# A change to a kernel

A Trainium2 kernel in raw Bass for eight cores. Each change is traced through the code before it is run; then its result is given, and at the end why.

## The inputs

From the reference program:

~~~python
kernel_name = 'mk_flamingo_gated_d4_seqx_r8_5a6b1c'
~~~

The reference program's inputs, by name, type and shape, before any split over the cores:

~~~text
x: float32 [8, 56, 256]
ctx_2048: float32 [8, 1500, 256]
mask_BxS2_ik0: int32 [8, 1500]
mask_BxS2_bf1: bool [8, 1500]
g_xattn: float32 [4]
g_ffn: float32 [4]
L0_xattn_Wq: float32 [256, 256]
L0_xattn_bq: float32 [256]
L0_xattn_Wk: float32 [256, 256]
L0_xattn_bk: float32 [256]
L0_xattn_Wv: float32 [256, 256]
L0_xattn_bv: float32 [256]
L0_xattn_Wo: float32 [256, 256]
L0_xattn_bo: float32 [256]
L0_xattn_ln_gamma: float32 [256]
L0_xattn_ln_beta: float32 [256]
L0_xattn_residual_scale: float32 []
L0_ffn_w_gate_router: float32 [8, 256]
L0_ffn_w_gate_proj: float32 [8, 96, 256]
L0_ffn_w_up_proj: float32 [8, 96, 256]
L0_ffn_w_down_proj: float32 [8, 256, 96]
L1_xattn_Wq: float32 [256, 256]
L1_xattn_Wk: float32 [256, 64]
L1_xattn_Wv: float32 [256, 64]
L1_xattn_Wo: float32 [256, 256]
L1_ffn_gate_w: float32 [32, 256]
L1_ffn_Wg: float32 [32, 96, 256]
L1_ffn_Wu: float32 [32, 96, 256]
L1_ffn_Wd: float32 [32, 256, 96]
L2_xattn_Wq: float32 [256, 256]
L2_xattn_Wg: float32 [256, 256]
L2_xattn_bg: float32 [256]
L2_xattn_Wkv: float32 [512, 256]
L2_xattn_Wo: float32 [256, 256]
L2_ffn_W_router: float32 [256, 8]
L2_ffn_We_gate: float32 [8, 256, 176]
L2_ffn_We_up: float32 [8, 256, 176]
L2_ffn_We_down: float32 [8, 176, 256]
L2_ffn_Ws_gate: float32 [256, 352]
L2_ffn_Ws_up: float32 [256, 352]
L2_ffn_Ws_down: float32 [352, 256]
L3_xattn_Wq: float32 [256, 256]
L3_xattn_bq: float32 [256]
L3_xattn_Wkv: float32 [256, 512]
L3_xattn_bkv: float32 [512]
L3_xattn_Wp: float32 [256, 256]
L3_xattn_bp: float32 [256]
L3_ffn_wa: float32 [256, 16]
L3_ffn_rg: float32 [16, 256, 128]
L3_ffn_rgb: float32 [16, 128]
L3_ffn_rw1: float32 [16, 256, 128]
L3_ffn_rb1: float32 [16, 128]
L3_ffn_rw2: float32 [16, 128, 256]
L3_ffn_rb2: float32 [16, 256]
L3_ffn_sg: float32 [2, 256, 128]
L3_ffn_sgb: float32 [2, 128]
L3_ffn_sw1: float32 [2, 256, 128]
L3_ffn_sb1: float32 [2, 128]
L3_ffn_sw2: float32 [2, 128, 256]
L3_ffn_sb2: float32 [2, 256]
~~~

## The kernel

This version passes the check below. Parts that the changes do not touch are left out, as marked.

~~~python
import math
import numpy as np
import concourse.bass as bass
from concourse import mybir
from contextlib import ExitStack
FP32 = mybir.dt.float32
BF16 = mybir.dt.bfloat16
U32 = mybir.dt.uint32
# ... lines 9 to 14 stand in the diff
X_AXIS = mybir.AxisListType.X
XY_AXES = mybir.AxisListType.XY
N_CORES = 8
B, S, D = 8, 56, 256
TP = 64
P2 = 2 * TP
T = 1500
KP, KN = 125, 12
KC = 500
H, HD = 16, 16
# ... lines 25 to 28 left out
def wait(engine, semaphore, value):
    if value > 0:
        engine.wait_ge(semaphore, value)
# ... lines 32 to 36 left out
    def sb(self, name, shape, dt=FP32):
        return (self.region or self.kept).enter_context(self.nc.sbuf_tensor(name, shape, dt))
    def sem(self, name):
        return self.kept.enter_context(self.nc.semaphore(name))
# ... lines 41 to 54 left out
    def sb(self, name, shape, dt=FP32):
        return self.stack.enter_context(self.P.nc.sbuf_tensor(f"{self.name}_{name}", shape, dt))
    def free(self):
        self.stack.close()
class Setup:
    def __init__(self, P):
        self.P = P
        P.x, P.xn = P.sb("x", [P2, D]), P.sb("xn", [P2, D])
        P.xnT = P.sb("xnT", [128, KT, P2])
        P.norm_stats, P.norm_mean_var = P.sb("norm_stats", [P2, 6]), P.sb("norm_mean_var", [P2, 2])
        P.norm_var_eps, P.norm_sd, P.norm_rstd = P.sb("norm_var_eps", [P2, 1]), P.sb("norm_sd", [P2, 1]), P.sb("norm_rstd", [P2, 1])
# ... lines 66 to 78 left out
    def sync(self, sp):
        P = self.P
        sp.dma_start(P.ctxT[:], P.dram["own_ctxT"].rearrange("(c p) t -> p c t", p=128)).then_inc(P.ctx_loaded, 16)
        sp.dma_start(P.x[:], P.dram["x"]).then_inc(P.x_loaded, 16)
        sp.dma_start(P.ident[:], P.dram["ident"]).then_inc(P.consts_loaded, 16)
        sp.dma_start(self.raw[:], P.dram["raw_gates"]).then_inc(P.consts_loaded, 16)
        sp.dma_start(P.consts[:], P.dram["consts"]).then_inc(P.consts_loaded, 16)
        sp.dma_start(P.pair_sum[:], P.dram["pair_sum"]).then_inc(P.consts_loaded, 16)
# ... lines 87 to 99 left out
class Norm:
    def __init__(self, P, stage, bridge=(0, 0, None)):
        self.P, self.n, self.bridge = P, stage + 1, bridge
        self.turned = [P.ps[:, 7 - c, 0:P2] for c in range(KT)]
# ... lines 104 to 123 left out
    def copy(self, act):
        P, nc, n = self.P, self.P.nc, self.n
        act.wait_ge(P.norm_turned, n)
        nc.scalar.activation(P.xnT[:, 1, :], self.turned[1], ACT.Copy).then_inc(P.xnT_ready, 1)
    def tensor(self, pe):
        self.turn(pe)
        self.P.keep_busy(self.bridge[1], self.bridge[2])
        pe.wait_ge(self.P.xnT_ready, 2 * self.n)
    def turn(self, pe):
        P, nc, n = self.P, self.P.nc, self.n
        pe.wait_ge(P.consts_loaded, 4 * 16)
        P.keep_busy(self.bridge[0], self.bridge[2])
        pe.wait_ge(P.norm_xn, n)
        for c in range(KT):
            last = nc.tensor.transpose(self.turned[c], P.xn[:, c * 128:(c + 1) * 128], P.ident[:])
        last.then_inc(P.norm_turned, 1)
class Weights:
    SHARED, EARLY_RING, LATE_RING = 4, 9, 7
    W_IN, W_DOWN = 2 * KT * 256, 2 * D
    def __init__(self, P, early_pairs):
        self.P, self.early_pairs = P, early_pairs
        P.weights = self
# ... lines 146 to 150 left out
        sb = self.P.sb
# ... lines 152 to 154 left out
    def allocate_late(self, keys, x3):
        shaped = lambda w_in, w_down: (w_in.rearrange("p (t c n) -> p t c n", t=2, c=KT), w_down.rearrange("p (t d) -> p t d", t=2))
        self.keys, self.x3 = keys, x3
        self.late.append(shaped(keys.wkv[:].rearrange("p c n -> p (c n)"), keys.bkv[:]))
        for r in range(2):
            at, end = r * (self.W_IN + self.W_DOWN), (r + 1) * (self.W_IN + self.W_DOWN)
            self.late.append(shaped(x3.early_free[:, at:at + self.W_IN], x3.early_free[:, at + self.W_IN:end]))
    def buffers(self, g):
        r, _ = self.place(g)
        return (self.early if g < self.early_pairs else self.late)[r]
    def place(self, g):
        if g < self.early_pairs:
# ... lines 167 to 175 stand in the diff
            if g >= self.early_pairs:
                through = max(self.early_pairs, g - self.LATE_RING + 1)
                if r == self.SHARED:
                    sp.wait_ge(self.keys.row_ready, 1)
                elif r == self.SHARED + 1:
                    sp.wait_ge(self.x3.score_done, self.x3.EARLY_FREE)
            wait(sp, P.up_done, through)
            wait(sp, P.down_done, through)
            w_in, w_down = self.buffers(g)
            sp.dma_start(w_in[:, :, :, 0:2 * F], P.dram[f"f{ffn.k}_w_in"][i]).then_inc(P.w_loaded[r], 16)
            sp.dma_start(w_down[0:F], P.dram[f"f{ffn.k}_w_down"][i]).then_inc(P.w_loaded[r], 16)
class Ffn:
    UP_BANKS, LEAD = (0, 1, 7, 5), 2
    UP_RING = len(UP_BANKS)
    def __init__(self, P, k, first, E, n, F, routing, per, biased=False):
# ... lines 191 to 194 left out
        sb = lambda name, shape, dt=FP32: P.sb(f"f{k}_{name}", shape, dt)
# ... lines 196 to 200 left out
        if k == 0:
            P.ffn_loaded = P.sem("ffn_loaded")
            P.router_done, P.logits_ready, P.exp_ready = P.sem("router_done"), P.sem("logits_ready"), P.sem("exp_ready")
            P.act_done, P.h_done, P.turn_done, P.hT_done = P.sem("act_done"), P.sem("h_done"), P.sem("turn_done"), P.sem("hT_done")
            P.acc_ready, P.comb_done = P.sem("acc_ready"), P.sem("comb_done")
            P.wT_wanted, P.wT_done, P.wT_ready = P.sem("wT_wanted"), P.sem("wT_done"), P.sem("wT_ready")
        if k == 0:
            P.act_g, P.h, P.hT, P.acc = P.sb("act_g", [P2, 2, 128]), P.sb("h", [P2, 2, 128]), P.sb("hT", [128, 2, P2]), P.sb("acc", [P2, D])
            P.route = P.sb("route", [P2, 4, 32])
            P.top, P.top_at, P.top_at_f = P.sb("top", [P2, 8]), P.sb("top_at", [P2, 8], U32), P.sb("top_at_f", [P2, 8])
            P.share, P.row_sums = P.sb("share", [P2, 2]), P.sb("row_sums", [P2, 3])
            P.w_blk, P.w_pair, P.w_blkT = P.sb("w_blk", [P2, 32]), P.sb("w_pair", [P2, 16]), P.sb("w_blkT", [32, P2])
# ... lines 213 to 218 left out
        self.turn_ps = [P.ps[0:F, 2 + b, 0:P2] for b in range(2)]
        self.acc_ps, self.comb_ps = P.ps[:, 4, 0:D], P.ps[:, 5, 0:D]
        self.logits_ps, self.wT_ps = P.ps[:, 6, 0:E], P.ps[0:n, 6, 128:128 + P2]
# ... lines 222 to 227 left out
    def tensor(self, pe):
# ... lines 229 to 236 left out
        def up(i):
            g = self.first + i
            r, lap = P.weights.place(g)
            w_in, _ = P.weights.buffers(g)
            pe.wait_ge(P.w_loaded[r], 32 * lap)
            wait(pe, P.h_done, g - self.UP_RING + 1)
# ... lines 243 to 252 left out
        def turn(i):
            g = self.first + i
            pe.wait_ge(P.h_done, g + 1)
            wait(pe, P.hT_done, g - 1)
            nc.tensor.transpose(self.turn_ps[i % 2], self.h[:, i % 2, :], P.ident[:]).then_inc(P.turn_done, 1)
        def down(i):
            g = self.first + i
            pe.wait_ge(P.hT_done, g + 1)
            _, w_down = P.weights.buffers(g)
# ... lines 262 to 280 left out
    def scalar(self, act):
# ... lines 282 to 285 left out
        if self.routing == "softmax_of_top":
            nc.scalar.activation(self.share[:, 1:2], self.share[:, 0:1], ACT.Exp).then_inc(P.exp_ready, 1)
        elif self.routing == "sigmoid":
            nc.scalar.activation(self.probs[:], self.logits[:], ACT.Sigmoid).then_inc(P.exp_ready, 1)
        else:
            nc.scalar.activation(self.probs[:], self.logits[:], ACT.Exp).then_inc(P.exp_ready, 1)
        P.load_table(gate_function)
        def gate(i):
            g = self.first + i
            act.wait_ge(P.up_done, g + 1)
            wait(act, P.h_done, g - 1)
            nc.scalar.activation(self.act_g[:, i % 2, :], self.up_ps[i % self.UP_RING][:, 0:F], gate_function).then_inc(P.act_done, 1)
        def take(i):
            g = self.first + i
            act.wait_ge(P.turn_done, g + 1)
            wait(act, P.down_done, g - 1)
            nc.scalar.activation(self.hT[:, i % 2, :], self.turn_ps[i % 2], ACT.Copy).then_inc(P.hT_done, 1)
# ... lines 303 to 307 left out
    def vector(self, dve):
# ... lines 309 to 311 left out
        for i in range(self.n // 2):
            g = self.first + i
            dve.wait_ge(P.act_done, g + 1)
            wait(dve, P.turn_done, g - 1)
# ... lines 316 to 329 left out
    def route(self, dve):
# ... lines 331 to 379 left out
        by_copy = self.w_blk[:].rearrange("p (i t) -> p i t", t=2)
# ... lines 381 to 400 left out
class Xattn0:
    HH, HQ, VW, NB, RING = 8, 4, 32, 4, 3
    def __init__(self, P):
        self.P = P
        self.norm = Norm(P, 0)
        sb, sem = lambda name, *a: P.sb("x0_" + name, *a), lambda name: P.sem("x0_" + name)
# ... lines 407 to 415 left out
        self.score_done, self.clip_done, self.exp_done, self.pv_done = sem("score_done"), sem("clip_done"), sem("exp_done"), sem("pv_done")
        self.num_done, self.den_done, self.taken, self.o_done = sem("num_done"), sem("den_done"), sem("taken"), sem("o_done")
        self.var_ready, self.std_ready = sem("var_ready"), sem("std_ready")
        self.score_ps = [P.ps[:, 3 + 2 * p:5 + 2 * p, :] for p in range(2)]
        self.out_ps = P.ps[:, 7, :]
# ... lines 421 to 446 left out
        last = u - self.RING
# ... lines 448 to 451 left out
    def tensor(self, pe, next_layer):
# ... lines 453 to 473 left out
        def scores(n):
            wait(pe, self.clip_done, n - 1)
# ... lines 476 to 480 left out
            last.then_inc(self.score_done, 1)
        def weigh(n):
            pe.wait_ge(self.exp_done, n + 1)
            for head in range(H):
                g, k = head % self.NB, head // self.NB
                h, r, a = head // self.HH, head // self.HQ % 2, head % self.HQ
                last = nc.tensor.matmul(self.out_ps[self.VW * g:self.VW * (g + 1), k * S:(k + 1) * S], self.v[:, n, head, :],
                                        self.probs[n % 2][:, r, h * self.HQ + a, :], start=(n == 0), stop=(n == KN - 1),
                                        skip_group_check=True)
            last.then_inc(self.pv_done, 1)
# ... lines 491 to 528 left out
    def scalar(self, act, next_layer):
# ... lines 530 to 539 left out
        for h in range(2):
            act.wait_ge(self.q_done, h + 1)
            nc.scalar.activation(self.qT[:, h, :], self.score_ps[h][:, 0, 0:S], ACT.Identity, bias=self.bq[:, h:h + 1]).then_inc(self.q_ready, 1)
        act.wait_ge(self.scale_ready, 1)
        for n in range(KN):
            act.wait_ge(self.clip_done, n + 1)
            wait(act, self.pv_done, n - 1)
            nc.scalar.activation(self.probs[n % 2][:], self.clipped[n % 2][:], ACT.Exp, bias=self.ebias[:, n:n + 1],
                                 scale=self.escale[:, n:n + 1]).then_inc(self.exp_done, 1)
# ... lines 549 to 554 left out
    def vector(self, dve, next_layer):
# ... lines 556 to 570 left out
        for n in range(KN):
            dve.wait_ge(self.score_done, n + 1)
            wait(dve, self.exp_done, n - 1)
            nc.vector.tensor_scalar(self.clipped[n % 2][:].rearrange("p h a q -> p h (a q)"), self.score_ps[n % 2][0:KP, :, 0:self.HH * S], -200.0, 200.0,
                                    ALU.max, ALU.min).then_inc(self.clip_done, 1)
        dve.wait_ge(self.pv_done, KN)
        nc.vector.tensor_copy(self.num[:], self.out_ps[:, 0:self.NB * S]).then_inc(self.num_done, 1)
# ... lines 578 to 584 left out
        nc.vector.tensor_tensor(self.oT[:, :, 0:S], self.num[:].rearrange("p (k q) -> p k q", q=S),
                                self.unit[:].rearrange("p (k q) -> p k q", q=S), ALU.mult).then_inc(self.taken, 1)
# ... lines 587 to 599 left out
class Xattn1:
    G, HG, GD, VW, MASKED, HIDDEN = 4, 4, 64, 32, -2.0 ** 100, -80.0
    PAIRS = 8
# ... lines 603 to 605 left out
    def __init__(self, P):
        self.P = P
        self.norm = Norm(P, 2)
        sb, sem = lambda name, *a: P.sb("x1_" + name, *a), lambda name: P.sem("x1_" + name)
# ... lines 610 to 620 left out
        self.score_done, self.exp_done, self.pv_done = sem("score_done"), sem("exp_done"), sem("pv_done")
        self.num_done, self.den_done, self.out_taken, self.o_done = sem("num_done"), sem("den_done"), sem("out_taken"), sem("o_done")
        self.shift_ps, self.out_ps, self.den_ps = P.ps[:, 6, 0:2 * P2], P.ps[:, 7, 0:self.WQ], P.ps[:, 7, 256:256 + self.WQ]
# ... lines 624 to 642 left out
    def project(self, pe, c3):
# ... lines 644 to 647 left out
        keys = slice(c3 * KC, (c3 + 1) * KC)
        for c in range(KT):
            nc.tensor.matmul(P.ps[:, 1 + c3, 0:KC], self.wk[:, c, :], P.ctxT[:, c, keys], start=(c == 0), stop=False)
        nc.tensor.matmul(P.ps[:, 1 + c3, 0:KC], self.k_pick[:], self.k_rows[:, keys], start=False, stop=True).then_inc(self.proj_done, 1)
    def take_projection(self, act, c3):
        P, nc = self.P, self.P.nc
        act.wait_ge(self.proj_done, c3 + 1)
        nc.scalar.activation(self.kx[:, c3 * KC:(c3 + 1) * KC], P.ps[:, 1 + c3, 0:KC], ACT.Copy).then_inc(self.proj_taken, 1)
# ... lines 656 to 677 left out
    def tensor(self, pe):
# ... lines 679 to 686 left out
        for u in range(2 * self.THIRDS * self.G):
            g, c3, t = u % self.G, u // self.G % self.THIRDS, u // self.G // self.THIRDS
            rows = slice(g * 32, (g + 1) * 32)
            if u % 2 == 0:
                wait(pe, self.max_done, u // 2 - 3)
            nc.tensor.matmul(self.bank(u), self.qx[rows, t * P2:(t + 1) * P2], self.kx[rows, c3 * KC:(c3 + 1) * KC], start=True, stop=True).then_inc(self.first_done, 1)
# ... lines 693 to 698 left out
        def scores(u):
            n, half = divmod(u, 2)
            wait(pe, self.exp_done, u - 2)
# ... lines 702 to 706 left out
            last.then_inc(self.score_done, 1)
        def weigh(n):
            pe.wait_ge(self.exp_done, 2 * n + 2)
            for g in range(self.G):
                last = nc.tensor.matmul(self.out_ps[self.VW * g:self.VW * (g + 1), :], self.v[:, n, g, :], self.probs[n % 2][:, g, :],
                                        start=(n == 0), stop=(n == KN - 1), skip_group_check=True)
            last.then_inc(self.pv_done, 1)
# ... lines 714 to 729 left out
    def scalar(self, act):
# ... lines 731 to 733 left out
        for u in range(2 * KN):
            n, half = divmod(u, 2)
            act.wait_ge(self.score_done, u + 1)
            wait(act, self.pv_done, n - 1)
            nc.scalar.activation(self.probs[n % 2][:, 2 * half:2 * half + 2, :], P.ps[0:KP, 2 * (u % 3):2 * (u % 3) + 2, 0:self.WQ], ACT.Exp,
                                 bias=self.ebias[:, n:n + 1], scale=self.escale[:, n:n + 1]).then_inc(self.exp_done, 1)
    def vector(self, dve):
# ... lines 741 to 756 left out
        dve.wait_ge(self.pv_done, KN)
        nc.vector.tensor_copy(self.num[:], self.out_ps).then_inc(self.num_done, 1)
# ... lines 759 to 764 left out
class Xattn2:
    RING = 3
    N_LOADS = 6
    def __init__(self, P):
        self.P = P
        self.norm = Norm(P, 4)
        sb, sem = lambda name, *a: P.sb("x2_" + name, *a), lambda name: P.sem("x2_" + name)
# ... lines 772 to 775 left out
        self.kv_done, self.low_done, self.relu_done, self.exp_done = (sem(n) for n in ("kv_done", "low_done", "relu_done", "exp_done"))
# ... lines 777 to 781 left out
        self.out_ps = P.ps[:, 5, 0:4 * TP].rearrange("p (h w t) -> p h w t", h=2, w=2)
# ... lines 783 to 797 left out
    def tensor(self, pe):
# ... lines 799 to 801 left out
        def project(n):
            wait(pe, self.v_done, n - 1)
            wait(pe, self.low_done, n - 1)
# ... lines 805 to 817 left out
        for bank, weights, done in ((self.q_ps, self.wq, self.q_done), (self.gate_ps, self.wg, self.gate_done)):
# ... lines 819 to 839 left out
    def scalar(self, act):
# ... lines 841 to 844 left out
        nc.scalar.activation(self.eq[:], self.lq[:], ACT.Exp).then_inc(self.q_exp, 1)
        for n in range(KN):
            r = n % self.RING
            act.wait_ge(self.kv_done, n + 1)
            wait(act, self.fk_done, n - 2)
            nc.scalar.activation(self.pos[r][:], self.k_ps[n % 2], ACT.Relu).then_inc(self.relu_done, 1)
            act.wait_ge(self.low_done, n + 1)
            nc.scalar.activation(self.ek[r][:], self.low[r][:], ACT.Exp).then_inc(self.exp_done, 1)
# ... lines 853 to 857 left out
    def vector(self, dve):
# ... lines 859 to 867 left out
        def features(n):
            r = n % self.RING
            dve.wait_ge(self.relu_done, n + 1)
            dve.wait_ge(self.exp_done, n + 1)
            wait(dve, self.sum_done, n - 2)
            nc.vector.tensor_tensor(self.fk[r][:], self.pos[r][:], self.ek[r][:], ALU.add).then_inc(self.fk_done, 1)
        for n in range(KN):
            r = n % self.RING
            dve.wait_ge(self.kv_done, n + 1)
            wait(dve, self.sum_done, n - 2)
            nc.vector.tensor_copy(self.vx[r][:, :, 0:128], self.v_ps[n % 2].rearrange("p (h d) -> p h d", h=2)).then_inc(self.v_done, 1)
            wait(dve, self.exp_done, n - 2)
# ... lines 880 to 898 left out
class Queries3:
    PAIRS = H // 2
# ... lines 901 to 905 left out
        sb, sem = lambda name, *a: P.sb("q3_" + name, *a), lambda name: P.sem("q3_" + name)
# ... lines 907 to 912 left out
        sb = lambda name, *a: P.sb("q3_" + name, *a)
# ... lines 914 to 929 left out
    def turn(self, pe):
        P, nc = self.P, self.P.nc
        pe.wait_ge(self.parts_done, 1)
        pe.wait_ge(P.ident16_ready, 1)
        turned = self.turn_ps.rearrange("p (n t) -> p n t", t=TP)
        for p in range(self.PAIRS):
            for t in range(2):
                last = nc.tensor.transpose(turned[:, 2 * p + t, :], self.q_parts[:, p].rearrange("p x d -> p (x d)"), P.ident16[0:TP, 0:TP])
        last.then_inc(self.turned, 1)
# ... lines 939 to 956 left out
    def spread(self, dve):
        P, nc = self.P, self.P.nc
        dve.wait_ge(self.turned, 1)
        nc.vector.tensor_tensor(self.qS[:], self.turn_ps.rearrange("p (n t) -> p n t", t=P2),
                                self.pair_mask[:].unsqueeze(1).broadcast_to([self.ROWS, self.PAIRS, P2]), ALU.mult).then_inc(self.qS_ready, 1)
class Keys3:
    TILES = 6
    SLABS = B * KN // TILES
    ROWS = TILES * KP
    PAIRS = B * KN // 2
# ... lines 967 to 969 left out
    def __init__(self, P, queries):
        self.P, self.queries = P, queries
        sb, sem = lambda name, *a: P.sb("k3_" + name, *a), lambda name: P.sem("k3_" + name)
        self.wkv, self.bkv = sb("wkv", [128, KT, 2 * D]), sb("bkv", [128, 2 * D])
        self.v_scale = sb("v_scale", [128, 2])
        self.row = sb("row", [KP, D])
# ... lines 976 to 980 left out
        self.turn_done, self.part0_done, self.rest_done = sem("turn_done"), sem("part0_done"), sem("rest_done")
# ... lines 982 to 997 left out
        self.steps = [w[:].bitcast(BF16) for w in self.whole]
# ... lines 999 to 1009 left out
    def sync(self, sp, first_keys):
        def load(s):
            r = s % self.CTX_RING
            wait(sp, self.kv_done, self.TILES * (s - self.CTX_RING + 1))
            sp.dma_start(self.ctx[r][:], self.P.dram["all_ctxT"][s].rearrange("p (c t) -> p c t", c=KT)).then_inc(self.ctx_in[r], 16)
        def store(s):
            for x, done in enumerate((self.part0_done, self.part1_done, self.part2_done)):
                sp.wait_ge(done, 2 * s + 2)
                sp.dma_start(self.kT_dram[x, :, s * self.ROWS:(s + 1) * self.ROWS].rearrange("(h p) t -> p h t", p=128),
                             self.part[x][:].rearrange("p h a n -> p h (a n)")).then_inc(self.stored[x], 16)
        sp.wait_ge(self.P.x_done, 6)
        for s in range(self.CTX_RING):
            load(s)
        for s in range(self.SLABS):
            if s >= 1 and s + self.CTX_RING - 1 < self.SLABS:
                load(s + self.CTX_RING - 1)
            if s >= self.LAG:
                store(s - self.LAG)
        for s in range(self.SLABS - self.LAG, self.SLABS - 1):
            store(s)
        first_keys(sp)
        store(self.SLABS - 1)
    def tensor(self, pe):
# ... lines 1033 to 1049 left out
        def turn(s, h):
            if h == 0:
                pe.wait_ge(self.khat_done, s + 1)
            wait(pe, self.part0_done, 2 * s + h)
            wait(pe, self.rest_done, 2 * s + h)
            for j in range(self.TILES):
                last = nc.tensor.transpose(self.turn_ps[:, j // 3, (j % 3) * KP:(j % 3 + 1) * KP],
                                           self.k[s % self.K_RING][:, j, h * 128:(h + 1) * 128], P.ident[0:KP, 0:KP])
            last.then_inc(self.turn_done, 1)
# ... lines 1059 to 1088 left out
    def scalar(self, act):
        P, nc = self.P, self.P.nc
        def seed(q):
            wait(act, self.kv_taken, q - self.PAIR_RING + 1)
            nc.scalar.activation(self.kv_ps[q % self.PAIR_RING], self.bkv[0:KP].unsqueeze(1).broadcast_to([KP, 2, 2 * D]), ACT.Copy).then_inc(self.seeded, 1)
        def take(q):
            s, i = divmod(q, self.TILES // 2)
            act.wait_ge(self.kv_done, 2 * q + 2)
            if i == 0:
                wait(act, self.turn_done, 2 * (s - self.K_RING + 1))
            nc.scalar.activation(self.k[s % self.K_RING][:, 2 * i:2 * i + 2, :], self.kv_ps[q % self.PAIR_RING][:, :, 0:D], ACT.Copy)
            nc.scalar.activation(self.v32[:, 2 * q:2 * q + 2, :], self.kv_ps[q % self.PAIR_RING][:, :, D:2 * D], ACT.Copy).then_inc(self.kv_taken, 1)
        def first_part(s, h):
            act.wait_ge(self.turn_done, 2 * s + h + 1)
            wait(act, self.stored[0], 16 * s)
            nc.scalar.activation(self.part[0][:, h], self.turn_ps, ACT.Copy).then_inc(self.part0_done, 1)
        def second_part(s, h):
            act.wait_ge(self.rest_done, 2 * s + h + 1)
            wait(act, self.stored[1], 16 * s)
            nc.scalar.activation(self.part[1][:, h], self.rest[h][:], ACT.Copy).then_inc(self.part1_done, 1)
# ... lines 1109 to 1112 left out
        self.queries.norm.root(act, ACT.Exp)
        act.wait_ge(self.marked, 2)
        seed(2)
        for q in range(self.PAIRS):
            s, i = divmod(q, self.TILES // 2)
# ... lines 1118 to 1122 left out
            if q + self.PAIR_RING < self.PAIRS:
# ... lines 1124 to 1133 left out
    def wide(self, t):
        return t[:].unsqueeze(2).broadcast_to([KP, self.TILES * H, HD])
    def gpsimd(self, pool):
        P, nc = self.P, self.P.nc
        def last_part(s):
            for h in range(2):
                pool.wait_ge(self.part1_done, 2 * s + h + 1)
                wait(pool, self.stored[2], 16 * s)
                nc.gpsimd.tensor_tensor(self.part[2][:, h], self.rest[h][:], self.part[1][:, h], ALU.subtract).then_inc(self.part2_done, 1)
        for s in range(self.SLABS):
            pool.wait_ge(self.steps_done, s + 1)
            nc.gpsimd.tensor_tensor(self.heads(self.k[s % self.K_RING][:]), self.wide(self.scale[s % 2]), self.heads(self.steps[s % 2]), ALU.mult)\
# ... lines 1146 to 1150 left out
    def vector(self, dve):
        P, nc, link = self.P, self.P.nc, self.P.link
        def largest(s):
            link(nc.vector.tensor_reduce(self.row[:], self.v32[:, s * self.TILES:(s + 1) * self.TILES, :].rearrange("p n d -> p d n"), X_AXIS, ALU.max,
                                         apply_absolute_value=True))
            link(nc.vector.tensor_tensor(self.vmax[:], self.vmax[:], self.row[:], ALU.max))
        def scales(s):
            r = s % 2
            dve.wait_ge(self.kv_taken, self.TILES // 2 * (s + 1))
            wait(dve, self.khat_done, s - 1)
# ... lines 1161 to 1163 left out
        def steps(s):
            link(nc.vector.tensor_tensor(self.heads(self.whole[s % 2][:]), self.heads(self.k[s % self.K_RING][:]), self.wide(self.inv[s % 2]), ALU.mult))
            nc.vector.tensor_copy(self.steps[s % 2], self.whole[s % 2][:]).then_inc(self.steps_done, 1)
        def rest(s, h):
            dve.wait_ge(self.part0_done, 2 * s + h + 1)
            wait(dve, self.part2_done, 2 * (s - 1) + h + 1)
# ... lines 1170 to 1173 left out
        for s in range(self.SLABS):
# ... lines 1175 to 1177 left out
            steps(s)
# ... lines 1179 to 1183 left out
        nc.vector.tensor_copy(self.row[:, 0:1], self.vmax[:, 0:1]).then_inc(self.vmax_turned, 1)
# ... lines 1185 to 1188 left out
        link(nc.vector.tensor_reduce(self.v_scale[:], self.vscale_ps[:, 0:2 * KP].rearrange("p (h t) -> p h t", h=2), X_AXIS, ALU.max))
        link(nc.vector.tensor_scalar(self.v_scale[:], self.v_scale[:], 1.0 / 127.0, 1e-8, ALU.mult, ALU.max))
        link(nc.vector.reciprocal(self.vinv[:], self.v_scale[:]))
# ... lines 1192 to 1195 left out
        nc.vector.tensor_copy(self.row[:], self.vscale_ps[0:KP, 256:256 + D]).then_inc(self.row_ready, 1)
class Xattn3:
    PAIRS = H // 2
    CHUNK = 1000
    NC = B * T // CHUNK
    TILES, SPARE = CHUNK // KP, 128 - KP
# ... lines 1202 to 1207 stand in the diff
    EARLY_FREE = PAIRS * NC - NC + SLOT
    ROWS = 3 * 2 * HD
    def __init__(self, P, queries, keys):
        self.P, self.queries, self.keys = P, queries, keys
        sb, sem = lambda name, *a: P.sb("x3_" + name, *a), lambda name: P.sem("x3_" + name)
        self.wp, self.bp = sb("wp", [128, KT, D]), sb("bp", [128, D])
        self.loaded = sem("loaded")
        self.v_scaled, self.v8_done, self.v8_by_pool = sem("v_scaled"), sem("v8_done"), sem("v8_by_pool")
        self.k_loaded = [sem(f"k_loaded{r}") for r in range(self.K_SLOTS)]
# ... lines 1217 to 1222 stand in the diff
        self.score_ps = [P.ps[:, 2 + 2 * r:4 + 2 * r, 0:KC] for r in range(2)]
        self.turn_ps = P.ps[:, 6, :].bitcast(BF16).rearrange("p (n t) -> p n t", t=P2)
        self.turned_steps = P.ps[0:KP, 6, :].bitcast(U16).rearrange("p (n a t) -> p n a t", a=2, t=TP)
        self.sums_ps = P.ps[:, 7, 0:self.HALF * 2 * S].rearrange("p (b t) -> p b t", b=self.HALF)
        self.out_ps = P.ps[:, 0, 0:2 * 2 * S].rearrange("p (h t) -> p h t", h=2)
    def allocate_maxima(self):
        sb = lambda name, *a: self.P.sb("x3_" + name, *a)
        self.largest, self.bias, self.m = sb("largest", [P2, 2, 2 * self.NC]), sb("bias", [P2, 2]), sb("m", [P2, 1])
    def allocate(self):
        P, keys = self.P, self.keys
        s = Scratch(P, "x3")
        width = self.SLOT * self.CHUNK
        keys_ring = s.sb("kS", [128, self.K_SLOTS * width], BF16)
        self.kS = [keys_ring[0:self.ROWS, r * width:(r + 1) * width] for r in range(self.K_SLOTS)]
        last_first = (self.PAIRS - 1) * self.NC // self.SLOT % self.K_SLOTS
        free = self.K_SLOTS - self.NC // self.SLOT
        self.early_free = keys_ring[:, (last_first - free) * width:(last_first + 1) * width].bitcast(FP32)
# ... lines 1240 to 1247 stand in the diff
        self.o_half, self.oT = s.sb("o_half", [128, 2, TP]), s.sb("oT", [128, 2, TP])
        self.delta = P.acc
        s.free()
    def early_loads(self, sp):
        dram = self.P.dram
        sp.dma_start(self.wp[:], dram["x3_wp"].rearrange("(c p) n -> p c n", p=128)).then_inc(self.loaded, 16)
        sp.dma_start(self.bp[:], dram["x3_bp"]).then_inc(self.loaded, 16)
# ... lines 1255 to 1267 stand in the diff
        for x in range(3):
            sp.dma_start(self.kS[r][x * 2 * HD:(x + 1) * 2 * HD, :],
                         self.keys.kT_dram[x, p * 2 * HD:(p + 1) * 2 * HD, c * self.CHUNK:(c + self.SLOT) * self.CHUNK]).then_inc(self.k_loaded[r], 16)
    def sync_first(self, sp):
        sp.wait_ge(self.keys.kv_done, B * KN)
        sp.wait_ge(self.keys.steps_done, self.keys.SLABS)
        needed = -(-self.FIRST_SLOTS * self.SLOT * self.CHUNK // self.keys.ROWS)
        for x in range(3):
            sp.wait_ge(self.keys.stored[x], 16 * needed)
        for u in range(self.FIRST_SLOTS):
            self.load(sp, u)
    def tensor(self, pe):
# ... lines 1280 to 1282 left out
        pe.wait_ge(self.keys.row_ready, 1)
        def scores(bank, g, k):
            slot, at = self.kS[g // self.SLOT % self.K_SLOTS], g % self.SLOT * self.CHUNK + k * KC
            return nc.tensor.matmul(bank, self.queries.qS[:, g // self.NC, :], slot[:, at:at + KC], start=True, stop=True)
        def first(g, k):
            u = g // self.SLOT
            if g % self.SLOT == 0 and k == 0:
                pe.wait_ge(self.k_loaded[u % self.K_SLOTS], 48 * (u // self.K_SLOTS + 1))
            wait(pe, self.max_done, 2 * g + k - (3 if g <= self.NC else 1))
            scores(self.first_bank(g, k), g, k).then_inc(self.first_done, 1)
        def second(g):
            wait(pe, self.exp_done, g - 1)
            if g == 0:
                pe.wait_ge(self.max_done, 2 * self.NC)
            for k in range(2):
                last = scores(self.score_ps[g % 2][:, k, :], g, k)
# ... lines 1299 to 1319 stand in the diff
            pe.wait_ge(self.sums_taken, h + 1)
            pe.wait_ge(self.pick_ready, 1)
            for b in range(self.HALF):
                last = nc.tensor.matmul(self.out_ps[b * 2 * HD:(b + 1) * 2 * HD, h], self.pick[:], self.sums_by_group[:, h, b], start=(h == 0), stop=True,
                                        skip_group_check=True)
            last.then_inc(self.added, 1)
        chunks = self.PAIRS * self.NC
        for g in range(self.AHEAD):
            for k in range(2):
                first(g, k)
# ... lines 1330 to 1349 stand in the diff
        P.keep_busy(self.BRIDGE, 1)
        pe.wait_ge(self.out_taken, 1)
        turned = P.ps[:, 3, 0:2 * 128].rearrange("p (h d) -> p h d", h=2)
        for h in range(2):
# ... lines 1354 to 1367 left out
    def scalar(self, act):
        P, nc = self.P, self.P.nc
        def exponential(g):
            p, c = divmod(g, self.NC)
# ... lines 1372 to 1389 stand in the diff
        wait(engine, self.v8_by_pool, g + 1 - by_vector)
    def gpsimd(self, pool):
        P, nc = self.P, self.P.nc
        pool.wait_ge(self.keys.row_ready, 1)
        for g in range(self.PAIRS * self.NC):
            p, c = divmod(g, self.NC)
            if g >= 2:
                self.wait_rounded(pool, g - 2)
            nc.gpsimd.tensor_tensor(self.v_steps[g % 2][:], self.keys.v32[:, c * self.TILES:(c + 1) * self.TILES, p * 2 * HD:(p + 1) * 2 * HD],
                                    self.keys.row[:, p * 2 * HD:(p + 1) * 2 * HD].unsqueeze(1).broadcast_to([KP, self.TILES, 2 * HD]), ALU.mult)\
                .then_inc(self.v_scaled, 1)
            if g % self.BY_VECTOR != 0:
                pool.wait_ge(self.v_scaled, g + 1)
                nc.gpsimd.tensor_scalar(self.v8[:, c * self.TILES:(c + 1) * self.TILES, p, :], self.v_steps[g % 2][:], ROUND, -ROUND, ALU.add, ALU.add)\
                    .then_inc(self.v8_by_pool, 1)
    def vector(self, dve):
        P, nc, link = self.P, self.P.nc, self.P.link
        def first(g):
            p, c = divmod(g, self.NC)
# ... lines 1409 to 1411 left out
            if c == self.NC - 1:
                dve.wait_ge(self.max_done, 2 * g + 2)
                link(nc.vector.tensor_reduce(self.m[:], self.largest[:, p % 2, :], X_AXIS, ALU.max, negate=True))
                link(nc.vector.tensor_tensor(self.m[:], self.m[:], self.queries.pair_scale[:, p:p + 1], ALU.mult))
# ... lines 1416 to 1424 stand in the diff
        def rounded_values(g):
            p, c = divmod(g, self.NC)
            if g % self.BY_VECTOR != 0:
                return
            dve.wait_ge(self.v_scaled, g + 1)
            nc.vector.tensor_scalar(self.v8[:, c * self.TILES:(c + 1) * self.TILES, p, :], self.v_steps[g % 2][:], ROUND, -ROUND, ALU.add, ALU.add)\
                .then_inc(self.v8_done, 1)
        chunks = self.PAIRS * self.NC
        dve.wait_ge(self.keys.row_ready, 1)
        for g in range(self.AHEAD):
            first(g)
            if self.AHEAD - 2 - self.V_AHEAD <= g < self.AHEAD - 2:
                rounded_values(g - self.AHEAD + 2 + self.V_AHEAD)
        dve.wait_ge(self.keys.part2_done, 2 * self.keys.SLABS)
# ... lines 1439 to 1446 stand in the diff
            if g + self.V_AHEAD < chunks:
# ... lines 1448 to 1453 stand in the diff
            link(nc.vector.tensor_scalar(self.rden[:, :, t], self.den[:], P.half_mask[:, t:t + 1], None, ALU.mult))
        by_copy = self.out[:].rearrange("p h (a t) -> p h a t", a=2)
        nc.vector.memset(by_copy[:, :, :, S:], 0.0)
# ... lines 1457 to 1463 stand in the diff
                                self.rden[:].rearrange("p n t -> p (n t)").unsqueeze(2).broadcast_to([P2, H, HD]), ALU.mult).then_inc(self.o_ready, 1)
        dve.wait_ge(self.o_turned, 1)
        back = P.ps[:, 1, 0:2 * 128].rearrange("p (h t) -> p h t", h=2)
        link(nc.vector.tensor_copy(self.o_half[:], back[:, :, 0:TP]))
# ... lines 1468 to 1471 left out
def build_program(nc, dram, out):
    P = Program(nc, dram, out)
    with P.kept:
# ... lines 1475 to 1479 left out
        f3 = Ffn(P, 3, 30, 16, 18, 128, "sigmoid", 1, biased=True)
        weights = Weights(P, f3.first)
        queries = Queries3(P)
        keys = Keys3(P, queries)
        x3 = Xattn3(P, queries, keys)
        with ExitStack() as P.region:
            P.ctxT = P.sb("ctxT", [128, KT, T])
            x0, x1, x2 = Xattn0(P), Xattn1(P), Xattn2(P)
            weights.allocate_early()
# ... lines 1489 to 1492 left out
        with ExitStack() as P.region:
            keys.allocate_values()
            queries.allocate()
            x3.allocate_maxima()
            keys.allocate()
            x3.allocate()
            weights.allocate_late(keys, x3)
        P.region = None
        stored = P.sem("stored")
        with nc.Block() as block:
            @block.sync
            def _(sp):
                setup.sync(sp)
                x0.early_loads(sp)
                f0.early_loads(sp)
                keys.early_loads(sp)
                for stage in (x1, f1, x2, f2, queries, x3, f3):
                    stage.early_loads(sp)
# ... lines 1511 to 1518 stand in the diff
            @block.tensor
            def _(pe):
                x0.tensor(pe, x1)
# ... lines 1522 to 1526 left out
                keys.tensor(pe)
                x3.tensor(pe)
                f3.tensor(pe)
            @block.scalar
            def _(act):
# ... lines 1532 to 1538 left out
                keys.scalar(act)
                x3.scalar(act)
                f3.scalar(act)
            @block.vector
            def _(dve):
# ... lines 1544 to 1550 left out
                f3.split_bias(dve)
                keys.vector(dve)
                x3.vector(dve)
                f3.vector(dve)
            @block.gpsimd
            def _(pool):
# ... lines 1557 to 1559 left out
                keys.gpsimd(pool)
                x3.gpsimd(pool)
def laid_out(i, core):
# ... lines 1563 to 1572 left out
    tile[0:S] = i["x"][core]
# ... lines 1574 to 1598 left out
    def pairs(a):
# ... lines 1600 to 1603 left out
    d["f0_w_down"] = pairs(tr(i["L0_ffn_w_down_proj"]))
    d["f1_router"] = i["L1_ffn_gate_w"].T
    d["f1_w_in"] = gate_up(tr(i["L1_ffn_Wg"]), tr(i["L1_ffn_Wu"]))
    d["f1_w_down"] = pairs(tr(i["L1_ffn_Wd"]))
# ... lines 1608 to 1615 left out
    d["f2_w_down"] = pairs(np.concatenate([i["L2_ffn_We_down"].reshape(-1, F, D), i["L2_ffn_Ws_down"].reshape(-1, F, D)]))
# ... lines 1617 to 1662 left out
~~~

## The check

Each version is built for the chip and then run in the instruction-level simulator with its race detector on. The run must end, and the outputs must be finite and agree with the reference within bounds. A version can fail by a data race, a semaphore race, a deadlock, NaN or inf, wrong values, a read of memory that it has not written, or a refusal by the build. The simulator fills memory that was never written with NaN and refuses most reads of bytes that still belong to an earlier tile.

## Change 1, to the kernel above

~~~diff
--- before.py
+++ after.py
@@ -9,6 +9,7 @@
 I32 = mybir.dt.int32
 U8 = mybir.dt.uint8
 U16 = mybir.dt.uint16
+FP16 = mybir.dt.float16
 I16 = mybir.dt.int16
 ALU = mybir.AluOpType
 ACT = mybir.ActivationFunctionType
@@ -167,9 +168,9 @@
             return g % self.EARLY_RING, g // self.EARLY_RING + 1
         r, lap = (g - self.early_pairs) % self.LATE_RING, (g - self.early_pairs) // self.LATE_RING + 1
         return r, lap + len(range(r, self.early_pairs, self.EARLY_RING))
-    def sync(self, sp, ffn):
+    def sync(self, sp, ffn, pairs=None):
         P = self.P
-        for i in range(ffn.n // 2):
+        for i in pairs or range(ffn.n // 2):
             g, F = ffn.first + i, ffn.F
             r, _ = self.place(g)
             through = g - self.EARLY_RING + 1
@@ -1202,6 +1203,7 @@
     AHEAD = NC + 2
     BRIDGE = 5
     GROUPS, HALF = 4, PAIRS // 2
+    DMA_EVERY, DMA_AT, STEP = 3, 1, 2.0 ** -24
     V_AHEAD, BY_SCALAR, BY_VECTOR = 3, 3, 4
     K_SLOTS, SLOT = 9, 2
     FIRST_SLOTS = 4
@@ -1217,6 +1219,7 @@
         self.first_done, self.max_done, self.bias_ready = sem("first_done"), sem("max_done"), sem("bias_ready")
         self.score_done, self.exp_done, self.spare_clear = sem("score_done"), sem("exp_done"), sem("spare_clear")
         self.pick_ready, self.sums_taken, self.added = sem("pick_ready"), sem("sums_taken"), sem("added")
+        self.turned_by_dma = sem("turned_by_dma")
         self.turn_done, self.copied, self.pv_done = sem("turn_done"), sem("copied"), sem("pv_done")
         self.out_taken, self.out_turned, self.o_ready, self.o_turned, self.oT_ready, self.o_done = (
             sem(n) for n in ("out_taken", "out_turned", "o_ready", "o_turned", "oT_ready", "o_done"))
@@ -1240,8 +1243,10 @@
         self.v8 = keys.values[0:KP].bitcast(BF16).rearrange("p (n h x d) -> p n h x d", h=self.PAIRS, x=2, d=2 * HD)[:, :, :, 0, :]
         self.v_steps = [s.sb(f"v_steps{r}", [KP, self.TILES, 2 * HD]) for r in range(2)]
         self.steps = [s.sb(f"steps{r}", [P2, self.CHUNK + self.SPARE], U16) for r in range(2)]
-        self.r8T = [s.sb(f"r8T{r}", [KP, self.TILES, 2, S], BF16) for r in range(2)]
-        self.out, self.o = s.sb("out", [P2, 2, 128]), s.sb("o", [P2, 2, 128])
+        self.tiled, self.tiledT = s.sb("tiled", [P2, self.TILES, 128], U16), s.sb("tiledT", [128, self.TILES, P2], U16)
+        self.r8T = [s.sb(f"r8T{r}", [KP, self.TILES, 2, S], U16) for r in range(2)]
+        self.out = s.sb("out", [P2, 2, 128])
+        self.o = self.out
         self.sums_by_group, self.pick = s.sb("sums_by_group", [P2, 2, self.HALF, 2 * S]), s.sb("pick", [P2, 2 * HD])
         self.sums, self.den = s.sb("sums", [P2, self.PAIRS, self.NC]), s.sb("den", [P2, self.PAIRS])
         self.rden = s.sb("rden", [P2, self.PAIRS, 2])
@@ -1255,13 +1260,31 @@
     N_LOADS = 2
     def first_bank(self, g, k):
         return self.P.ps[:, 2 * (g % 2 if g < self.NC else 0) + k, 0:KC]
-    def sync(self, sp):
+    def sync(self, sp, next_weights):
         for x in range(3):
             sp.wait_ge(self.keys.stored[x], 16 * self.keys.SLABS)
         sp.wait_ge(self.keys.row_ready, 1)
-        for u in range(self.FIRST_SLOTS, self.PAIRS * self.NC // self.SLOT):
-            wait(sp, self.score_done, self.SLOT * (u - self.K_SLOTS + 1))
+        slots, chunks = self.PAIRS * self.NC // self.SLOT, self.PAIRS * self.NC
+        for u in range(self.FIRST_SLOTS, self.K_SLOTS):
             self.load(sp, u)
+        sp.wait_ge(self.spare_clear, 3)
+        for g in range(chunks):
+            if self.by_dma(g):
+                sp.wait_ge(self.exp_done, g + 1)
+                wait(sp, self.pv_done, g - self.DMA_EVERY + 1)
+                sp.dma_start(self.tiledT[:], self.tiled[:].rearrange("p n t -> p (n t)"), transpose=True).then_inc(self.turned_by_dma, 16)
+            u = self.K_SLOTS + g // self.SLOT
+            if g % self.SLOT == self.SLOT - 1 and u < slots:
+                sp.wait_ge(self.score_done, g + 1)
+                self.load(sp, u)
+            if g == self.EARLY_FREE:
+                next_weights(sp)
+    def by_dma(self, g):
+        return g % self.DMA_EVERY == self.DMA_AT
+    def by_matmul(self, g):
+        return g - (g + 2) // 3
+    def chunk_of(self, j):
+        return j + (j + 1) // 2
     def load(self, sp, u):
         r = u % self.K_SLOTS
         p, c = divmod(u * self.SLOT, self.NC)
@@ -1299,21 +1322,26 @@
             last.then_inc(self.score_done, 1)
         def turn(g):
             pe.wait_ge(self.exp_done, g + 1)
-            pe.wait_ge(self.spare_clear, 2)
-            wait(pe, self.copied, g)
-            bits = self.steps[g % 2][:].bitcast(BF16)
+            pe.wait_ge(self.spare_clear, 3)
+            wait(pe, self.copied, self.by_matmul(g))
+            bits = self.steps[self.by_matmul(g) % 2][:].bitcast(BF16)
             for i in range(self.TILES):
                 last = nc.tensor.transpose(self.turn_ps[:, i, :], bits[:, i * KP:i * KP + 128], P.ident16[:])
             last.then_inc(self.turn_done, 1)
         def weigh(g):
             p, c = divmod(g, self.NC)
             self.wait_rounded(pe, g)
-            pe.wait_ge(self.copied, g + 1)
+            if self.by_dma(g):
+                pe.wait_ge(self.turned_by_dma, 16 * (g // self.DMA_EVERY + 1))
+                counts = self.tiledT[0:KP].bitcast(FP16).rearrange("p n (a t) -> p n a t", a=2)[:, :, :, 0:S]
+            else:
+                pe.wait_ge(self.copied, self.by_matmul(g) + 1)
+                counts = self.r8T[self.by_matmul(g) % 2][:].bitcast(FP16)
             if g == self.HALF * self.NC:
                 pe.wait_ge(self.sums_taken, 1)
             for i in range(self.TILES):
                 row = i % self.GROUPS * 2 * HD
-                last = nc.tensor.matmul(self.sums_ps[row:row + 2 * HD, p % self.HALF], self.v8[:, c * self.TILES + i, p, :], self.r8T[g % 2][:, i].rearrange("p a t -> p (a t)"),
+                last = nc.tensor.matmul(self.sums_ps[row:row + 2 * HD, p % self.HALF], self.v8[:, c * self.TILES + i, p, :], counts[:, i],
                                         start=(c == 0 and i < self.GROUPS), stop=(c == self.NC - 1 and i >= self.TILES - self.GROUPS), skip_group_check=True)
             last.then_inc(self.pv_done, 1)
         def add_groups(h):
@@ -1330,20 +1358,24 @@
             if g >= self.AHEAD - 2:
                 second(g - self.AHEAD + 2)
         for g in range(chunks):
-            turn(g)
+            if not self.by_dma(g):
+                turn(g)
             if g + self.AHEAD < chunks:
                 first(g + self.AHEAD, 0)
             if g + 2 < chunks:
                 second(g + 2)
             else:
                 P.keep_busy(2, 1)
-            if g >= 1:
+            if g >= 2 and self.by_dma(g - 2):
+                weigh(g - 2)
+            if g >= 1 and not self.by_dma(g - 1):
                 weigh(g - 1)
             if g + self.AHEAD < chunks:
                 first(g + self.AHEAD, 1)
             if g == chunks - self.NC // 2:
                 pe.wait_ge(self.max_done, 2 * chunks)
                 add_groups(0)
+        weigh(chunks - 2)
         weigh(chunks - 1)
         P.keep_busy(self.BRIDGE, 1)
         add_groups(1)
@@ -1372,18 +1404,25 @@
             if c == 0:
                 act.wait_ge(self.bias_ready, p + 1)
             act.wait_ge(self.score_done, g + 1)
-            wait(act, self.turn_done, g - 1)
-            nc.scalar.activation(self.steps[g % 2][:, 0:self.CHUNK].rearrange("p (k n) -> p k n", k=2), self.score_ps[g % 2], ACT.Exp, bias=self.bias[:, p % 2:p % 2 + 1],
+            if self.by_dma(g):
+                wait(act, self.turned_by_dma, 16 * (g // self.DMA_EVERY))
+                steps = self.tiled[:].rearrange("p (k n) t -> p k n t", k=2)[:, :, :, 0:KP]
+            else:
+                wait(act, self.turn_done, self.by_matmul(g) - 1)
+                steps = self.steps[self.by_matmul(g) % 2][:, 0:self.CHUNK].rearrange("p (k n t) -> p k n t", k=2, t=KP)
+            nc.scalar.activation(steps, self.score_ps[g % 2].rearrange("p k (n t) -> p k n t", t=KP), ACT.Exp, bias=self.bias[:, p % 2:p % 2 + 1],
                                  scale=self.queries.pair_scale[:, p:p + 1], accum_out=self.sums[:, p, c:c + 1]).then_inc(self.exp_done, 1)
         chunks = self.PAIRS * self.NC
         exponential(0)
         for g in range(chunks):
             if g + 1 < chunks:
                 exponential(g + 1)
-            if g % self.BY_SCALAR == 0:
-                act.wait_ge(self.turn_done, g + 1)
-                wait(act, self.pv_done, g - 1)
-                nc.scalar.activation(self.r8T[g % 2][:], self.turned_steps[:, :, :, 0:S], ACT.Copy).then_inc(self.copied, 1)
+            j = self.by_matmul(g)
+            if not self.by_dma(g) and j % self.BY_SCALAR == 0:
+                act.wait_ge(self.turn_done, j + 1)
+                if j >= 2:
+                    act.wait_ge(self.pv_done, self.chunk_of(j - 2) + 1)
+                nc.scalar.activation(self.r8T[j % 2][:], self.turned_steps[:, :, :, 0:S], ACT.Copy).then_inc(self.copied, 1)
     def wait_rounded(self, engine, g):
         by_vector = g // self.BY_VECTOR + 1
         engine.wait_ge(self.v8_done, by_vector)
@@ -1416,9 +1455,11 @@
                 wait(dve, self.exp_done, self.NC * (p - 1))
                 nc.vector.tensor_scalar(self.bias[:, p % 2:p % 2 + 1], self.m[:], math.log(255.0), None, ALU.add).then_inc(self.bias_ready, 1)
         def copied(g):
-            dve.wait_ge(self.turn_done, g + 1)
-            wait(dve, self.pv_done, g - 1)
-            nc.vector.tensor_copy(self.r8T[g % 2][:], self.turned_steps[:, :, :, 0:S]).then_inc(self.copied, 1)
+            j = self.by_matmul(g)
+            dve.wait_ge(self.turn_done, j + 1)
+            if j >= 2:
+                dve.wait_ge(self.pv_done, self.chunk_of(j - 2) + 1)
+            nc.vector.tensor_copy(self.r8T[j % 2][:], self.turned_steps[:, :, :, 0:S]).then_inc(self.copied, 1)
         def taken(h):
             dve.wait_ge(self.pv_done, (h + 1) * self.HALF * self.NC)
             nc.vector.tensor_copy(self.sums_by_group[:, h], self.sums_ps).then_inc(self.sums_taken, 1)
@@ -1439,8 +1480,9 @@
         nc.vector.tensor_reduce(self.pick[:], P.ident[:].rearrange("p (j d) -> p d j", d=2 * HD), X_AXIS, ALU.add).then_inc(self.pick_ready, 1)
         for r in range(2):
             nc.vector.memset(self.steps[r][:, self.CHUNK:], 0).then_inc(self.spare_clear, 1)
+        nc.vector.memset(self.tiled[:, :, KP:], 0).then_inc(self.spare_clear, 1)
         for g in range(chunks):
-            if g % self.BY_SCALAR != 0:
+            if not self.by_dma(g) and self.by_matmul(g) % self.BY_SCALAR != 0:
                 copied(g)
             if g == self.HALF * self.NC:
                 taken(0)
@@ -1448,6 +1490,7 @@
                 rounded_values(g + self.V_AHEAD)
             if g + self.AHEAD < chunks:
                 first(g + self.AHEAD)
+        dve.wait_ge(self.exp_done, chunks)
         link(nc.vector.tensor_reduce(self.den[:], self.sums[:], X_AXIS, ALU.add))
         link(nc.vector.reciprocal(self.den[:], self.den[:]))
         for t in range(2):
@@ -1457,7 +1500,7 @@
         taken(1)
         dve.wait_ge(self.added, 2)
         for h in range(2):
-            last = nc.vector.tensor_scalar(by_copy[:, h, :, 0:S], self.out_ps[:, h].rearrange("p (a t) -> p a t", a=2), self.keys.v_scale[:, h:h + 1], None, ALU.mult)
+            last = nc.vector.tensor_scalar(by_copy[:, h, :, 0:S], self.out_ps[:, h].rearrange("p (a t) -> p a t", a=2), self.keys.v_scale[:, h:h + 1], 1.0 / self.STEP, ALU.mult, ALU.mult)
         last.then_inc(self.out_taken, 1)
         dve.wait_ge(self.out_turned, 1)
         nc.vector.tensor_tensor(self.o[:].rearrange("p h (n e) -> p (h n) e", e=HD), P.ps[:, 3, 0:2 * 128].rearrange("p (n e) -> p n e", e=HD),
@@ -1511,8 +1554,8 @@
                 for f in (f0, f1, f2):
                     weights.sync(sp, f)
                 keys.sync(sp, x3.sync_first)
-                x3.sync(sp)
-                weights.sync(sp, f3)
+                x3.sync(sp, lambda sp: weights.sync(sp, f3, range(weights.LATE_RING)))
+                weights.sync(sp, f3, range(weights.LATE_RING, f3.n // 2))
                 sp.wait_ge(P.x_done, 9)
                 sp.dma_start(out, P.x[0:S, :]).then_inc(stored, 16)
                 sp.wait_ge(stored, 16)
~~~

### Trace

1. Hunks in order.
 - `FP16` is added.
 - `Weights.sync` takes `pairs`.
 - Constants `DMA_EVERY, DMA_AT, STEP` and semaphore `turned_by_dma` appear.
 - Buffers `tiled` and `tiledT` (U16) are added, `r8T` becomes U16, and `o` aliases `out`.
 - `Xattn3.sync` is rewritten: DMA transposes, k-ring loads, and f3 weight loads at `EARLY_FREE`. `by_dma`, `by_matmul` and `chunk_of` are new.
 - PE `turn`/`weigh` use j indices, and the trip on which a DMA chunk is weighed changes.
 - ACT `exponential` writes `tiled` or `steps`, and its copy uses j.
 - DVE `copied` uses j, a third memset is added, `exp_done` is awaited at the end, and the output is scaled by `1.0 / self.STEP`.
 - The block calls change.

2. Constants. NC = 12000/1000 = 12, chunks = 96, slots = 48, TILES = 8, AHEAD = 14, EARLY_FREE = 96-12+2 = 86. `by_dma`: 1, 4, ..., 94. `by_matmul`: 0→0, 2→1, 3→2, 5→3, 6→4. `chunk_of`: 0→0, 1→2, 2→3, 3→5, 4→6. The two are inverse on matmul chunks.

3. Is every weigh done once and in order? g=1: 0. g=2: none. g=3: 1, 2. g=4: 3. g=5: none. g=6: 4, 5. g=94: 93. g=95: 93 is not a DMA chunk and 94 is, so none. After the loop come 94 and 95. The sequence is 0..95, so `pv_done` still counts chunks and `start=(c == 0 ...)` is issued first in each pair's group.

4. `tiled` reuse. exp(4) overwrites what DMA(1) reads; `wait(act, self.turned_by_dma, 16 * (g // self.DMA_EVERY))` gives 16. exp(94) waits 16*31 = 496, and DMAs 1..91 number 31. Closed.

5. `tiledT` reuse. DMA(4) overwrites what weigh(1) reads: `pv_done` ≥ 2 covers chunks 0 and 1. PE waited for 16 before weigh(1), so DMA(4) is issued only after DMA(1) is complete; one transpose is in flight and the semaphore is not shared by two. The final PE wait is 16*32 = 512 from 32 DMAs.

6. `steps` and `r8T` slots. exp(5), j=3, writes slot 1 and needs turn j=1: `turn_done` ≥ 2. The turn with j=3 needs `copied` ≥ 3, so the single `turn_ps` bank is emptied. The copy with j=3 waits `pv_done` ≥ chunk_of(1)+1 = 3, after weigh(2), which read slot 1. ACT copies j%3==0 and DVE the others, both tests on the same j. Each copy needs a turn that waited for the earlier copy, so `copied` increments are ordered.

7. Deadlock? ACT iteration 3 issues exp(4), needing DMA(1), which needs `exp_done` 2 and `spare_clear` 3. The third clear comes on DVE after first(0..13), which need slots 4 to 6; SP issues slots 4 to 8 before `sp.wait_ge(self.spare_clear, 3)`. No cycle. PE's weigh(1) at g=3 needs only DMA(1).

8. Late ring loads. u = 9+g//2 at odd g waits `score_done` g+1; the old wait was 2*(u-8), the same (g=1: 2; g=77: 78). Load u holds chunks g+17 and g+18, first needed by PE at iteration g+3. The DMA wait ahead of it is at most `pv_done` g-2, i.e. weigh(g-3), issued by PE iteration g-1. The last load is u=47 at g=77. No cycle.

9. Weights at g=86. `range(7)` is truthy and gives g=30..36; `through` = 30, so earlier FFN work is done. r=4 waits `row_ready`, r=5 waits `score_done` 86, reached from PE iteration 83. `early_free` is slots 3..6: last_first = 42%9 = 6, last holding u=39..42, chunks 78..85. Later u=43..47 sit in 7, 8, 0, 1, 2. The remaining pairs 7 and 8 wait for f3's own progress, and SP calls them only after the loop. Closed.

10. Is the scratch memory of `tiled` still in use by keys? The second scores wait for `max_done` 24, hence chunk 11 in slot 5, which SP loads only after `stored` reaches 16*SLABS for all three parts. ACT's write of `tiled` follows `score_done`. DVE's memset follows `part2_done` and first(13), which needs slot 6. Ordered. The memset touches columns 125..127 and exp columns 0..124, disjoint; the DMA reads both after waits.

11. Layout. The source [128, 1024] has column n*128+key; transposed it lands as `tiledT[key, n, t]`. `[0:KP]` drops the spare rows; (a t) with 0:S gives [125, 8, 2, 56], and `counts[:, i]` has 112 columns, as in `r8T`. The output is [32, 112]; the moving pattern is no longer flattened but counts match. The transpose is issued from SP, as the Trainium skill's DMA page requires, with 2-byte data, an SBUF destination and 128 partitions. That page also wants 32-byte alignment; `steps` at 2006 bytes each precede `tiled`, and the allocator's padding is not printed, so this stays open. There is no other transposing stream in the printed lines.

12. Numbers. A count n as U16 bits read as FP16 is n*2^-24, subnormal or exact. U16-to-U16 copies keep n exactly; products with BF16 integers accumulate in fp32 and are multiplied by 2^24. The denominator comes from `accum_out`, unscaled. Consistent. Whether subnormal FP16 survives TensorE, the Trainium skill does not say; the exponents alone give no fault.

13. Exp operands. The output is [128, 2, 4, 125] and the input view `p k (n t)` is the same shape with 4*125 = 500: three free dims each. Exp order is keys in order, tile k*4+n.

14. `o = out`. PE reads `out`, then DVE waits `out_turned` before overwriting all 256 columns; PE reads again after `o_ready`. The output `tensor_scalar` has one pointer and one immediate scalar: legal. `dve.wait_ge(self.exp_done, chunks)` covers the sums of chunks 94 and 95, which no copy on DVE orders any longer.

15. Space: +2048 +2048 -1024 = 3072 bytes per partition in a scratch that appears to overlay that of keys; the total cannot be formed.

16. Weighing. The index maps, waits and ring orders hold on the first, middle and last trips. Left open are alignment or shape rules for the transposing DMA, space, and FP16 subnormals. The riskiest new access is the DMA rewrite of `tiledT` beside PE's reads, closed by `wait(sp, self.pv_done, g - self.DMA_EVERY + 1)`. A pass is expected; a build refusal is the next most likely result.

Verdict before the run: it passes the check (chance of passing: 76 in 100).

### Result

The version passed the check. It also gave the right result on a Trainium2 chip.

## Why change 1 passed

A near version deadlocked:

~~~text
DeadlockException: Deadlock detected!
simulate(): machine quiescent with 24 timeline(s) still parked — deadlock:
  core 0 I-4767: parked on SemWait { wait: SyncWait { sync_type: semaphore, id: 184, ant_name: Some("x3_sums_taken"), wait_mode: sem_ge_imm, wait_value: Some(2), wait_reg: None }, receive_overhead_ns: 12 }
  core 0 I-6181: parked on SemWait { wait: SyncWait { sync_type: semaphore, id: 107, ant_name: Some("norm_var"), wait_mode: sem_ge_imm, wait_value: Some(8), wait_reg: None }, receive_overhead_ns: 8 }
[cut]
~~~

From that version to this one:

~~~diff
--- before.py
+++ after.py
@@ -1376,4 +1376,5 @@
                 pe.wait_ge(self.max_done, 2 * chunks)
                 add_groups(0)
+        weigh(chunks - 2)
         weigh(chunks - 1)
         P.keep_busy(self.BRIDGE, 1)
~~~

The place that could most easily break is the tail of PE's loop. A DMA-turned chunk is weighed two trips late, by `if g >= 2 and self.by_dma(g - 2)`, and a matmul-turned chunk one trip late. At g = 95, chunk 93 is not a DMA chunk (93 % 3 = 0) and chunk 94 is (94 % 3 = 1), so that trip weighs nothing. Both 94 and 95 remain for after the loop, and `weigh(chunks - 2)` supplies 94 before `weigh(chunks - 1)`. That makes 96 increments of `pv_done`.

DVE's `taken(1)` waits for `(h + 1) * self.HALF * self.NC` = 2 * 4 * 12 = 96. Without the added line `pv_done` stops at 95, so `taken(1)` never runs and `x3_sums_taken` stays at 1. `add_groups(1)` on PE waits for 2, which is the message's I-4767. The wait on `norm_var` for 8 is likely downstream, since f3's work follows.

The deciding rule comes from the code: every chunk must be weighed exactly once, because the wait is for an absolute count. The other risk, SP rewriting `tiledT` under PE's reads, is closed by `wait(sp, self.pv_done, g - self.DMA_EVERY + 1)`.

The trace in hindsight. The forecast was right. Step 3 decided it: it ran g = 94 and g = 95 and found "After the loop come 94 and 95", the very line the near version lacks, though it did not compare the total 96 with the wait in `taken(1)`. Steps 4, 5 and 6 closed the buffer reuse; their values 16, 496, 512, 2 and 3 recount correctly. One clause is too narrow: step 7 says that `weigh(1)` "needs only DMA(1)", but `weigh` also calls `self.wait_rounded(pe, g)`. DVE's part of that wait is met by `rounded_values(0)`, which stands before the third memset, so step 7's conclusion of no cycle is unharmed. The result settles the doubts left open in steps 11, 12 and 15: alignment and shape of the transposing DMA, small FP16 values through TensorE, and space; the chip run gave the right result as well. Steps 11 and 15 rested on allocation that is not printed.

To carry over. When a loop's consumer is delayed by different distances for different kinds of item, list the items left after the last trip. Then check that the drain calls bring the completion semaphore to the absolute count its final waiter expects.
